# Tensor engine's start of layers 0 to 2 reordered (inner products of the first two units run first), and the last two blocks of the last unit of those layers drained one at a time on the Vector engine

A Trainium2 kernel in raw Bass, reviewed for correctness before it was run.

## The reference

~~~python
import numpy as np
import jax
import jax.numpy as jnp
def _softmax(x, axis=-1):
    return jax.nn.softmax(x, axis=axis)
def _gelu(x):
    return jax.nn.gelu(x, approximate=True)
def _silu(x):
    return jax.nn.silu(x)
def _sigmoid(x):
    return jax.nn.sigmoid(x)
def _layernorm(x, axis=-1, eps=1e-5):
    m = jnp.mean(x, axis=axis, keepdims=True)
    v = jnp.var(x, axis=axis, keepdims=True)
    return (x - m) / jnp.sqrt(v + eps)
def _scatter_add(tgt, idx, src, axis=0):
    return tgt.at[idx].add(src)
def _segment_sum(src, seg, n):
    return jax.ops.segment_sum(src, seg, n)
kernel_name = 'mk_conv_preact_d4_conv_nchw16_39d9e1'
def setup_inputs(seed: int = 0):
    np.random.seed(seed)
    _w = jnp.asarray
    def _rec_inputs():
        import jax
        import jax.numpy as jnp
        _gk = jax.random.key(seed)
        x = -7.109e-05 + 0.9999 * jax.random.normal(jax.random.fold_in(_gk, 1), (8, 16, 512, 512), jnp.float32)
        return x
    x = _rec_inputs()
    def _L0_conv_setup():
        import jax, jax.numpy as jnp
        import numpy as np
        B, C_IN, H, W = (16, 16, 512, 512)
        C_OUT, KH, KW = (16, 3, 3)
        N_EXPERTS = 3
        key = jax.random.key(seed)
        k1, k2, k3, k4 = jax.random.split(key, 4)
        x = jax.random.normal(k1, (B, C_IN, H, W), dtype=jnp.float32)
        fan_in = C_IN * KH * KW
        bound = np.sqrt(6.0 / fan_in)
        w_experts = jax.random.uniform(k2, (N_EXPERTS, C_OUT, C_IN, KH, KW), minval=-bound, maxval=bound, dtype=jnp.float32)
        bias = jnp.zeros((C_OUT,), dtype=jnp.float32)
        fc_bound = 1.0 / np.sqrt(C_IN)
        fc_w = jax.random.uniform(k3, (N_EXPERTS, C_IN), minval=-fc_bound, maxval=fc_bound, dtype=jnp.float32)
        fc_b = jnp.zeros((N_EXPERTS,), dtype=jnp.float32)
        return {'x': x, 'w_experts': w_experts, 'bias': bias, 'fc_w': fc_w, 'fc_b': fc_b}
    _L0_conv_all = _L0_conv_setup()
    _L0_conv_in = {k: v for k, v in _L0_conv_all.items() if k in ('w_experts', 'bias', 'fc_w', 'fc_b', )}
    del _L0_conv_all
    def _L1_conv_setup():
        import jax, jax.numpy as jnp
        import numpy as np
        K_SIZE = 3
        PAD = K_SIZE // 2
        def _diag_L(n, k):
            half = k // 2
            d = np.zeros(n, dtype=np.float32)
            d[:half] = 1.0
            d[n - half:] = 1.0
            if 2 * half < k:
                d[half] = 1.0
            return d
        def _circular_pad(w, H, W, k, p):
            w = jnp.roll(jnp.pad(jnp.flip(w, -1), ((0, 0), (0, 0), (0, 0), (0, W - k))), -p, axis=-1)
            w = jnp.roll(jnp.pad(jnp.flip(w, -2), ((0, 0), (0, 0), (0, H - k), (0, 0))), -p, axis=-2)
            return w
        key = jax.random.key(seed)
        kx, kw = jax.random.split(key)
        x = jax.random.normal(kx, (16, 16, 256, 256), dtype=jnp.float32)
        weight = jax.random.normal(kw, (16, 16, 3, 3), dtype=jnp.float32) * (2.0 / (16 * 9)) ** 0.5
        return {'x': x, 'weight': weight}
    _L1_conv_all = _L1_conv_setup()
    _L1_conv_in = {k: v for k, v in _L1_conv_all.items() if k in ('weight', )}
    del _L1_conv_all
    def _L2_conv_setup():
        import jax, jax.numpy as jnp
        import numpy as np
        K_SIZE = 3
        PAD = K_SIZE // 2
        def _diag_L(n, k):
            half = k // 2
            d = np.zeros(n, dtype=np.float32)
            d[:half] = 1.0
            d[n - half:] = 1.0
            if 2 * half < k:
                d[half] = 1.0
            return d
        def _circular_pad(w, H, W, k, p):
            w = jnp.roll(jnp.pad(jnp.flip(w, -1), ((0, 0), (0, 0), (0, 0), (0, W - k))), -p, axis=-1)
            w = jnp.roll(jnp.pad(jnp.flip(w, -2), ((0, 0), (0, 0), (0, H - k), (0, 0))), -p, axis=-2)
            return w
        key = jax.random.key(seed)
        kx, kw = jax.random.split(key)
        x = jax.random.normal(kx, (16, 16, 256, 256), dtype=jnp.float32)
        weight = jax.random.normal(kw, (16, 16, 3, 3), dtype=jnp.float32) * (2.0 / (16 * 9)) ** 0.5
        return {'x': x, 'weight': weight}
    _L2_conv_all = _L2_conv_setup()
    _L2_conv_in = {k: v for k, v in _L2_conv_all.items() if k in ('weight', )}
    del _L2_conv_all
    def _L3_conv_setup():
        import jax, jax.numpy as jnp
        import numpy as np
        KERNEL = 5
        PADDING = 2
        key = jax.random.key(seed)
        k1, k2 = jax.random.split(key)
        x = jax.random.normal(k1, (16, 16, 512, 512), dtype=jnp.float32)
        filter_w = jax.random.normal(k2, (16, 16, KERNEL), dtype=jnp.float32)
        return {'x': x, 'filter_w': filter_w}
    _L3_conv_all = _L3_conv_setup()
    _L3_conv_in = {k: v for k, v in _L3_conv_all.items() if k in ('filter_w', )}
    del _L3_conv_all
    return {
        "x": x,
        "L0_conv_w_experts": _L0_conv_in["w_experts"],
        "L0_conv_bias": _L0_conv_in["bias"],
        "L0_conv_fc_w": _L0_conv_in["fc_w"],
        "L0_conv_fc_b": _L0_conv_in["fc_b"],
        "L1_conv_weight": _L1_conv_in["weight"],
        "L2_conv_weight": _L2_conv_in["weight"],
        "L3_conv_filter_w": _L3_conv_in["filter_w"],
    }
def reference(x, L0_conv_w_experts, L0_conv_bias, L0_conv_fc_w, L0_conv_fc_b, L1_conv_weight, L2_conv_weight, L3_conv_filter_w):
    import jax
    import jax.numpy as jnp
    def _L0_conv_ref(x, w_experts, bias, fc_w, fc_b):
        import jax, jax.numpy as jnp
        import numpy as np
        B, C_IN, H, W = (16, 16, 512, 512)
        C_OUT, KH, KW = (16, 3, 3)
        N_EXPERTS = 3
        pooled = x.mean(axis=(2, 3))
        routing = jax.nn.softmax(pooled @ fc_w.T + fc_b, axis=1)
        kernels = jnp.einsum('bn,noihw->boihw', routing, w_experts)
        xp = jnp.pad(x, ((0, 0), (0, 0), (1, 1), (1, 1)), mode='reflect')
        def conv_one(xi, ki):
            return jax.lax.conv_general_dilated(xi[None], ki, window_strides=(1, 1), padding='VALID', dimension_numbers=('NCHW', 'OIHW', 'NCHW'))[0]
        out = jax.vmap(conv_one)(xp, kernels)
        return out + bias[None, :, None, None]
    def _L1_conv_ref(x, weight):
        import jax, jax.numpy as jnp
        import numpy as np
        K_SIZE = 3
        PAD = K_SIZE // 2
        def _diag_L(n, k):
            half = k // 2
            d = np.zeros(n, dtype=np.float32)
            d[:half] = 1.0
            d[n - half:] = 1.0
            if 2 * half < k:
                d[half] = 1.0
            return d
        def _circular_pad(w, H, W, k, p):
            w = jnp.roll(jnp.pad(jnp.flip(w, -1), ((0, 0), (0, 0), (0, 0), (0, W - k))), -p, axis=-1)
            w = jnp.roll(jnp.pad(jnp.flip(w, -2), ((0, 0), (0, 0), (0, H - k), (0, 0))), -p, axis=-2)
            return w
        B, Ci, H, W = x.shape
        k, p = (K_SIZE, PAD)
        w_pad = _circular_pad(weight, H, W, k, p)
        dL = jnp.asarray(np.outer(_diag_L(H, k), _diag_L(W, k)))
        Lw = jnp.fft.fft2(w_pad * dL)
        Kx = jnp.fft.ifft2(x, norm='ortho')
        z = jnp.einsum('oihw,bihw->bohw', Lw, Kx)
        y = jnp.fft.fft2(z, norm='ortho')
        return jnp.real(y).astype(x.dtype)
    def _L2_conv_ref(x, weight):
        import jax, jax.numpy as jnp
        import numpy as np
        K_SIZE = 3
        PAD = K_SIZE // 2
        def _diag_L(n, k):
            half = k // 2
            d = np.zeros(n, dtype=np.float32)
            d[:half] = 1.0
            d[n - half:] = 1.0
            if 2 * half < k:
                d[half] = 1.0
            return d
        def _circular_pad(w, H, W, k, p):
            w = jnp.roll(jnp.pad(jnp.flip(w, -1), ((0, 0), (0, 0), (0, 0), (0, W - k))), -p, axis=-1)
            w = jnp.roll(jnp.pad(jnp.flip(w, -2), ((0, 0), (0, 0), (0, H - k), (0, 0))), -p, axis=-2)
            return w
        B, Ci, H, W = x.shape
        k, p = (K_SIZE, PAD)
        w_pad = _circular_pad(weight, H, W, k, p)
        dL = jnp.asarray(np.outer(_diag_L(H, k), _diag_L(W, k)))
        Lw = jnp.fft.fft2(w_pad * dL)
        Kx = jnp.fft.ifft2(x, norm='ortho')
        z = jnp.einsum('oihw,bihw->bohw', Lw, Kx)
        y = jnp.fft.fft2(z, norm='ortho')
        return jnp.real(y).astype(x.dtype)
    def _L3_conv_ref(x, filter_w):
        import jax, jax.numpy as jnp
        import numpy as np
        KERNEL = 5
        PADDING = 2
        k = filter_w.shape[-1]
        kernel = filter_w[..., :, None] * jnp.eye(k, dtype=filter_w.dtype)
        out = jax.lax.conv_general_dilated(x, kernel, window_strides=(1, 1), padding=((PADDING, PADDING), (PADDING, PADDING)), dimension_numbers=('NCHW', 'OIHW', 'NCHW'))
        return out
    def _gn(v, G=8, eps=1e-5):
        B_, C_, H_, W_ = v.shape
        g = v.reshape(B_, G, C_ // G, H_, W_)
        m = jnp.mean(g, axis=(2, 3, 4), keepdims=True)
        s = jnp.var(g, axis=(2, 3, 4), keepdims=True)
        return ((g - m) / jnp.sqrt(s + eps)).reshape(v.shape)
    def _ln_c(v, eps=1e-6):
        m = jnp.mean(v, axis=1, keepdims=True)
        s = jnp.var(v, axis=1, keepdims=True)
        return (v - m) / jnp.sqrt(s + eps)
    def _ln_t(v, eps=1e-5):
        m = jnp.mean(v, axis=-1, keepdims=True)
        s = jnp.var(v, axis=-1, keepdims=True)
        return (v - m) / jnp.sqrt(s + eps)
    def _to_tokens(v):
        B_, C_, H_, W_ = v.shape
        return v.reshape(B_, C_, H_ * W_).transpose(0, 2, 1)
    def _from_tokens(t, like):
        B_, C_, H_, W_ = like.shape
        return t.transpose(0, 2, 1).reshape(B_, C_, H_, W_)
    x = x + _L0_conv_ref(_gn(x), L0_conv_w_experts, L0_conv_bias, L0_conv_fc_w, L0_conv_fc_b)
    x = x + _L1_conv_ref(_gn(x), L1_conv_weight)
    x = x + _L2_conv_ref(_gn(x), L2_conv_weight)
    x = x + _L3_conv_ref(_gn(x), L3_conv_filter_w)
    return x
_drawn_inputs = setup_inputs
def setup_inputs(seed=0):
    import zlib
    import numpy as np
    out = dict(_drawn_inputs(seed))
    spreads = {'L0_conv_bias': (0.0, 0.285), 'L0_conv_fc_b': (0.0, 0.307)}
    factors = {'L0_conv_fc_w': 198.039}
    for name, (base, spread) in spreads.items():
        noise = np.random.default_rng([zlib.crc32(name.encode()), seed]).standard_normal(out[name].shape)
        drawn = base * np.exp(spread * noise) if base else spread * noise
        out[name] = jnp.asarray(drawn.astype(out[name].dtype))
    for name, factor in factors.items():
        out[name] = (out[name] * factor).astype(out[name].dtype)
    return out
~~~

## The kernel before

This version passed the check below.

Parts that the change does not touch are left out, as marked.

~~~python
import concourse.bass as bass
from concourse import mybir
from contextlib import ExitStack
N_IMG, C, H, W = 8, 16, 512, 512
P = 128
ROWS = P // C
BLOCKS = 4
UNITS = H // (ROWS * BLOCKS)
Q = 32
LAYERS = 4
PAD = 2
WP = W + 2 * PAD
EARLY = 2
SLOTS = 4
HALF = BLOCKS // 2
TAPS = 3
EXPERTS = 3
SCRATCH = 4096
GROUP_EPS = 1e-5
SPLIT_SCALE = 64.0
SQUARE_COLS = 3 * TAPS * Q
DIAGONAL_COLS = 2 * TAPS * Q
OUTER, INNER = (0, 3), (1, 2)
SQUARE_PIECES = [(0, -1, 1, 0), (0, 0, 3, C), (1, 5, 3, 0), (1, 8, 1, 3 * C)]
DIAGONAL_PIECES = [(0, 0, -1), (0, 1, 0), (0, 2, 1), (0, 3, 2), (1, 0, 1), (1, 1, 2), (1, 2, 3), (1, 3, 4)]
def build(nc, x, experts, bands, averages, small, out):
    fp32, fp16 = mybir.dt.float32, mybir.dt.float16
    ALU, ACT, AX = mybir.AluOpType, mybir.ActivationFunctionType, mybir.AxisListType
    EXTRA = [0, 1, 1, 0]
    STEPS = [2 * UNITS + n for n in EXTRA]
    W_COLS = [SQUARE_COLS, SQUARE_COLS, SQUARE_COLS, DIAGONAL_COLS]
    SMALL_STEPS = (5 + 2 * EARLY) * LAYERS + 6 + sum(EXTRA)
    DMA = 16
    ctx = ExitStack()
    with ctx:
        def sb(name, shape, dt):
            return ctx.enter_context(nc.sbuf_tensor(name, shape, dt))
        def sem(name):
            return ctx.enter_context(nc.semaphore(name))
# ... lines 40 to 60 left out
        shift = sb("shift", [P, 1], fp32)
        zed = sb("zed", [P, EXPERTS], fp32)
        logits = sb("logits", [P, EXPERTS], fp32)
        top = sb("top", [P, 2], fp32)
        expd = sb("expd", [P, EXPERTS], fp32)
        total = sb("total", [P, 2], fp32)
        routing = sb("routing", [P, EXPERTS], fp32)
        psum = ctx.enter_context(nc.psum_tensor("psum", [P, 2, BLOCKS, W], fp32))
        fc_w, fc_b, bias = tiny[:, 0:EXPERTS], tiny[:, EXPERTS:2 * EXPERTS], tiny[:, 2 * EXPERTS:2 * EXPERTS + 1]
        mean_ps, var_ps, logit_ps = psum[:, 0, 0, 0:1], psum[:, 0, 1, 0:1], psum[:, 0, 2, 0:EXPERTS]
        waiting = [split[:, k, :, :, :].rearrange("p b s w -> p (b s w)")[:, 0:2 * BLOCKS * W].bitcast(fp32) for k in (2, 3)]
        stage = image[:, UNITS - 1, :, :].rearrange("p b w -> p (b w)")
        first_in = [sem(f"first_in{k}") for k in range(4)]
        x_in = [sem(f"x_in{k}") for k in range(4)]
        tail_in = [sem(f"unit{12 + k}_in") for k in range(4)]
        x_out = [sem(f"x_out{k}") for k in range(4)]
        moved = [sem("moved_14"), sem("moved_15")]
        windows_in = [sem(f"windows_in{k}") for k in range(4)]
        far_in = {k: sem(f"far_in{k}") for k in (0, 3)}
        row0_in = sem("row0_in")
        consts_in = sem("consts_in")
        bands_in = sem("bands_in")
        fixed_high = sem("fixed_high")
        fixed_low = sem("fixed_low")
        filled = sem("filled")
        high_done = sem("high_done")
        low_done = sem("low_done")
        split_done = sem("split_done")
        bias_done = sem("bias_done")
        conv_done = sem("conv_done")
        y_done = sem("y_done")
        stats_done = sem("stats_done")
        agg_done = sem("agg_done")
        mean_done = sem("mean_done")
        var_p_done = sem("var_p_done")
        var_done = sem("var_done")
        var_eps_done = sem("var_eps_done")
        root_done = sem("root_done")
        zed_done = sem("zed_done")
        logit_done = sem("logit_done")
        top_done = sem("top_done")
        exp_done = sem("exp_done")
        mixed_done = sem("mixed_done")
        mix_high = sem("mix_high")
        mix_low = sem("mix_low")
        dve_step = sem("dve_step")
        block = ctx.enter_context(nc.Block())
        def halves(img, layer, i, k, h):
            return img * (2 * LAYERS * UNITS) + i * 8 + (2 * layer * UNITS + 2 * k + h)
        def step_in_layer(layer, i, k, h):
            first_unit = isinstance(i, int) and i == 0 and k == 0
            return 2 * k + h + (0 if first_unit else EXTRA[layer])
        def step(img, layer, i, k, h):
            return img * sum(STEPS) + i * 8 + (sum(STEPS[:layer]) + step_in_layer(layer, i, k, h) + 1)
        def edge_step(img, layer):
            return img * sum(STEPS) + (sum(STEPS[:layer]) + 3)
        def scalars_step(layer):
            return 5 * (layer + 1) + sum(2 * EARLY + EXTRA[l] + (6 if l == 0 else 0) for l in range(layer))
        def far_side(layer, u, k):
            return None if layer == 3 and u > 0 else {0: -1, 3: 1}.get(k)
        def far_dmas(layer, u, k):
            return 0 if far_side(layer, u, k) is None else 2 if layer < 3 else 1
        def near_dmas(layer, u, k):
            of_own_run = 8
            return of_own_run + (1 if layer == 3 and k in (0, 3) and far_side(layer, u, k) is None else 0)
        def windows_level(img, layer, i, k, dmas=near_dmas):
            def up_to(l, n):
# ... lines 128 to 140 left out
        def image_block(i, k, b):
            return image[:, :, :, :].rearrange("p (i k) b w -> p i k b w", k=4)[:, bass.ds(i, 1), k, b, :]
        def image_half(i, k, h, n=HALF):
            v = image[:, :, :, :].rearrange("p u b w -> p (u b) w")
            return v[:, bass.ds(i * (4 * BLOCKS) + (k * BLOCKS + h * HALF), n), :]
        def runs(t, first, n, start, step_size, count, length):
            a = t[first:first + n]
            return bass.AP(a.tensor, a.offset + start, [[a.ap[0][0], n], [step_size, count], [1, length]])
        def sources(layer, u, k, side, first):
            at = lambda slot, b: (slot % SLOTS * BLOCKS + b) * (2 * WP)
            if side == 0:
# ... lines 152 to 169 left out
        def fetch_windows(engine, done, layer, u, k, side, far=False):
            slot = k % 2 * BLOCKS * 4 * WP
            def share(first):
                return [run for run in sources(layer, u, k, side, first)
                        if far == (run[1] == 1 and side == far_side(layer, u, k))]
            if layer < 3:
                for window, row, n_rows, into in SQUARE_PIECES:
                    if row // ROWS == side:
                        for part in range(2):
                            for b, n, t, first, at in share(row % ROWS * C):
                                engine.dma_start(runs(windows, into + part * 4 * C, n_rows * C, slot + (b * 4 + window) * WP, 4 * WP, n, WP),
                                                 runs(t, first, n_rows * C, at + part * WP, 2 * WP, n, WP)).then_inc(done, DMA)
            else:
                for window, g, quadrant in DIAGONAL_PIECES:
                    if quadrant // 4 == side:
# ... lines 185 to 187 left out
                        for b, n, t, first, at in share(quadrant % 4 * Q):
                            engine.dma_start(runs(windows, g * Q, Q, slot + (b * 4 + window * 2) * WP + c0, 4 * WP, n, WP + c1 - c0),
                                             runs(t, first, Q, at + c0 + skew + PAD, 2 * WP, n, WP + c1 - c0)).then_inc(done, DMA)
        @block.sync
        def _(sp):
# ... lines 193 to 195 left out
            def windows_step(img, layer, i, k, u):
                if u >= 2:
                    level = sp.to_reg(halves(img, layer, i, k - 1, 0))
                    sp.wait_ge(bands_in, DMA)
                    sp.wait_ge(conv_done, level)
                level = sp.to_reg(step(img, layer, i, k, 1))
                sp.wait_ge(bands_in, DMA)
                sp.wait_ge(split_done, level)
                fetch_windows(sp, windows_in[k], layer, u, k, 0)
                fetch_windows(sp, windows_in[k], layer, u, k, -1)
                if u < UNITS - 1 and far_side(layer, u, k) != 1:
                    level = sp.to_reg(step(img, layer, i, k + 1, 0))
                    sp.wait_ge(bands_in, DMA)
                    sp.wait_ge(split_done, level)
                fetch_windows(sp, windows_in[k], layer, u, k, 1)
            def store_step(img, i, k):
                level = sp.to_reg(halves(img, 3, i, k, 2))
                sp.wait_ge(bands_in, DMA)
                sp.wait_ge(y_done, level)
                store_unit(img, i, k)
            sp.dma_start(stage[:, 0:sum(W_COLS[1:])], bands).then_inc(bands_in, DMA)
            for u in range(UNITS):
# ... lines 218 to 220 left out
                if u == UNITS - 1:
                    sp.wait_ge(fixed_low, 3)
                for b in range(BLOCKS):
                    sp.dma_start(image_block(i, k, b), dram_rows(x, 0, i, k, b)).then_inc(first_in[k], DMA)
                if u == 3:
                    sp.dma_start(group_avg[:, :], averages).then_inc(consts_in, DMA)
                    sp.dma_start(tiny[:, :], small).then_inc(consts_in, DMA)
                    sp.dma_start(expert_w[:, :, :], experts).then_inc(consts_in, DMA)
            sp.wait_ge(filled, 1)
            with sp.Fori(0, N_IMG) as img:
                for layer in range(3):
# ... lines 232 to 256 left out
                with sp.If(img < N_IMG - 1):
                    for n, k in enumerate((2, 3)):
# ... lines 259 to 263 left out
                        sp.wait_ge(tail_in[k], level)
                        sp.dma_start(image[:, UNITS - 2 + n, :, :].rearrange("p b w -> p (b w)"), waiting[n]).then_inc(moved[n], DMA)
            for k in range(4):
                sp.wait_ge(x_out[k], x_level(N_IMG - 1, 3))
        @block.gpsimd
        def _(pool):
# ... lines 270 to 278 left out
            def pad_half(img, layer, i, k, h):
                level = pool.to_reg(step(img, layer, i, k, h))
                pool.wait_ge(filled, 1)
                pool.wait_ge(low_done, level)
                pad_columns(layer, split[:, k, HALF * h:HALF * h + HALF, :, :]).then_inc(split_done, 1)
            def far_step(img, layer, i, k, u):
                if u >= 2:
                    level = pool.to_reg(halves(img, layer, i, k - 1, 0))
                    pool.wait_ge(filled, 1)
                    pool.wait_ge(conv_done, level)
                if u == UNITS - 1 and EXTRA[layer]:
                    level = pool.to_reg(img * (2 * DMA) + layer * DMA)
                    pool.wait_ge(filled, 1)
                    pool.wait_ge(row0_in, level)
                if u == 0 and EXTRA[layer]:
# ... lines 294 to 296 left out
                else:
                    level = pool.to_reg(step(img, layer, i, k, 1))
                pool.wait_ge(filled, 1)
                pool.wait_ge(split_done, level)
                fetch_windows(pool, far_in[k], layer, u, k, far_side(layer, u, k), far=True)
            LOAD_LAG = 5
            def divmod_unit(i, k):
                return i + k // 4, k % 4
            def reload_step(img, i, k):
                with pool.If(img < N_IMG - 1):
                    level = pool.to_reg(x_level(img, i))
                    pool.wait_ge(filled, 1)
                    pool.wait_ge(x_out[k], level)
                    following = nc.s_assert_within(img + 1, 1, N_IMG - 1, skip_runtime_bounds_check_because="only images before the last come here")
# ... lines 311 to 319 left out
            nc.gpsimd.memset(ones[:, :], 1.0)
            nc.gpsimd.memset(minus_half[:, :], -0.5).then_inc(filled, 1)
            pool.wait_ge(filled, 1)
            inverse_root(1)
            with pool.Fori(0, N_IMG) as img:
                for layer in range(LAYERS):
# ... lines 326 to 329 left out
                    if EXTRA[layer]:
                        level = pool.to_reg(edge_step(img, layer))
                        pool.wait_ge(filled, 1)
                        pool.wait_ge(low_done, level)
                        pad_columns(layer, wrap[:, :, :]).then_inc(split_done, 1)
                    far_step(img, layer, 0, 0, 0)
                    for k in range(1, 4):
                        for h in range(2):
                            if layer == 0 and k >= 2:
                                level = pool.to_reg(step(img, layer, 0, k, h))
                                pool.wait_ge(filled, 1)
                                pool.wait_ge(high_done, level)
                                for col in (0, WP - 1):
                                    nc.gpsimd.memset(split[:, k, HALF * h:HALF * h + HALF, :, col:col + 1], 0.0)
                            pad_half(img, layer, 0, k, h)
                    def four_units(i, first):
                        for k in range(4):
                            for h in range(2):
# ... lines 348 to 363 left out
        def _(act):
            def normalize(into, source, partitions=slice(0, P)):
                return nc.scalar.activation(into, source, ACT.Identity, bias=shift[partitions, :], scale=scale[partitions, :])
            def high_half(img, layer, i, k, h):
                source = image_half(i, k, h)
                if not (isinstance(i, int) and i == 0 and k < EARLY):
                    act.wait_ge(low_done, step(img, layer, i, k, h) - 2)
                    normalize(normed[:, step_in_layer(layer, i, k, h) % 2, :, :], source)
                normalize(split[:, k, HALF * h:HALF * h + HALF, 0, PAD:PAD + W], source).then_inc(high_done, 1)
            def high_unit(img, layer, i, k):
                act.wait_ge(conv_done, halves(img, layer, i - 1, k, 2))
                if k == 3 and layer < 3:
                    act.wait_ge(far_in[0], windows_level(img, layer, i, 0, far_dmas))
                else:
                    act.wait_ge(windows_in[(k + 1) % 4], windows_level(img, layer, i - 1 if k < 3 else i, (k + 1) % 4))
                for h in range(2):
                    high_half(img, layer, i, k, h)
                if layer == 0:
                    add_bias(img, i, k)
            def add_bias(img, i, k):
# ... lines 384 to 390 left out
                whole = image_half(i, k, 0, BLOCKS)
                nc.scalar.activation(whole, whole, ACT.Identity, bias=bias, scale=1.0).then_inc(bias_done, 1)
            def load_tail(img):
                following = nc.s_assert_within(img + 1, 1, N_IMG - 1, skip_runtime_bounds_check_because="only images before the last come here")
                for k in (0, 2, 3, 1):
# ... lines 396 to 404 left out
                    for b in range(BLOCKS):
                        into = image_block(3, k, b) if k < 2 else waiting[k - 2][:, b * W:(b + 1) * W]
                        act.dma_start(into, dram_rows(x, following, 3, k, b)).then_inc(tail_in[k], DMA)
            act.wait_ge(bands_in, DMA)
            at = 0
            for layer in (1, 2, 3):
                nc.scalar.activation(weights[layer][:, 0, :], stage[:, at:at + W_COLS[layer]], ACT.Copy,
                                     scale=SPLIT_SCALE).then_inc(fixed_high, 1)
                at += W_COLS[layer]
            with act.Fori(0, N_IMG) as img:
# ... lines 415 to 445 left out
        def _(dve):
            done = [0]
            def early_normalize(img, layer, k, h, edge=None):
                partitions = slice(0, P) if edge is None else edge
                if edge is not None:
                    dve.wait_ge(low_done, edge_step(img, layer) - 2)
                    into, source = normed[edge, 0, 0, :], image[edge, UNITS - 1, BLOCKS - 1, :]
                else:
                    if k > 0:
                        dve.wait_ge(low_done, step(img, layer, 0, k, h) - 2)
                    into, source = normed[:, step_in_layer(layer, 0, k, h) % 2, :, :], image_half(0, k, h)
                nc.vector.tensor_scalar(into, source, scale[partitions, :], shift[partitions, :],
                                        ALU.mult, ALU.add).then_inc(dve_step, 1)
                done[0] += 1
                return img * SMALL_STEPS + done[0]
            def low_half(img, layer, i, k, h):
                dve.wait_ge(high_done, step(img, layer, i, k, h))
                nc.vector.tensor_tensor(split[:, k, HALF * h:HALF * h + HALF, 1, PAD:PAD + W],
                                        normed[:, step_in_layer(layer, i, k, h) % 2, :, :],
                                        split[:, k, HALF * h:HALF * h + HALF, 0, PAD:PAD + W],
                                        ALU.subtract).then_inc(low_done, 1)
            def early_half(img, layer, k, h):
                dve.wait_ge(dve_step, early_normalize(img, layer, k, h))
                low_half(img, layer, 0, k, h)
            def first_unit(img, layer):
                normalized = [early_normalize(img, layer, 0, h) for h in range(2)]
                for h in range(2):
                    dve.wait_ge(dve_step, normalized[h])
                    low_half(img, layer, 0, 0, h)
            def low_unit(img, layer, i, k):
                low_half(img, layer, i, k, 0)
                low_half(img, layer, i, k, 1)
            def statistics(i, k, h):
                v = stats[:, :, :, :].rearrange("p u b s -> p (u b) s")
                for b in range(HALF):
                    block_no = i * (4 * BLOCKS) + (k * BLOCKS + h * HALF + b)
                    last = nc.vector.bn_stats(v[:, bass.ds(block_no, 1), :].rearrange("p o s -> p (o s)"),
                                              image[:, :, :, :].rearrange("p u b w -> p (u b) w")[:, bass.ds(block_no, 1), :].rearrange("p o w -> p (o w)"))
                last.then_inc(stats_done, 1)
            def output_half(img, layer, i, k, h, ahead=None):
                dve.wait_ge(conv_done, halves(img, layer, i, k, h + 1))
                if layer == 0:
                    dve.wait_ge(bias_done, img * UNITS + i * 4 + (k + 1))
                x_half = image_half(i, k, h)
                nc.vector.scalar_tensor_tensor(x_half, psum[:, k % 2, HALF * h:HALF * h + HALF, :], 1.0 / SPLIT_SCALE ** 2,
                                               x_half, ALU.mult, ALU.add).then_inc(y_done, 1)
                if ahead is not None:
                    low_half(img, layer, *ahead, h)
                if layer < 3:
                    dve.wait_ge(y_done, halves(img, layer, i, k, h + 1))
                    statistics(i, k, h)
            def output_unit(img, layer, i, k, ahead=None):
                output_half(img, layer, i, k, 0, ahead)
                output_half(img, layer, i, k, 1, ahead)
            def next_statistics(img, *units):
                with dve.If(img < N_IMG - 1):
                    for i, k in units:
                        if isinstance(i, int) and i == 3:
                            dve.wait_ge(tail_in[k], tail_level(img))
                        else:
                            dve.wait_ge(x_in[k], x_in_level(img, i))
                        statistics(i, k, 0)
                        statistics(i, k, 1)
            def waiting_statistics(img):
                with dve.If(img < N_IMG - 1):
                    for n, k in enumerate((2, 3)):
                        dve.wait_ge(tail_in[k], tail_level(img))
                        for b in range(BLOCKS):
                            last = nc.vector.bn_stats(stats[:, UNITS - 2 + n, b, :], waiting[n][:, b * W:(b + 1) * W])
                            if b % HALF == HALF - 1:
                                last.then_inc(stats_done, 1)
            def last_statistics(img):
                with dve.If(img < N_IMG - 1):
                    dve.wait_ge(tail_in[1], tail_level(img))
                    statistics(3, 1, 0)
                    statistics(3, 1, 1)
                    level = dve.to_reg(halves(img, LAYERS, 4, 0, 0))
                    dve.wait_ge(consts_in, 3 * DMA)
                    dve.wait_ge(stats_done, level)
            def small(img, instruction):
                done[0] += 1
                instruction.then_inc(dve_step, 1)
                dve.wait_ge(dve_step, img * SMALL_STEPS + done[0])
            def partition_moments():
                nc.vector.bn_aggr(agg[:, :], stats[:, :, :, :].rearrange("p u b s -> p (u b s)")).then_inc(agg_done, 1)
            def partition_share(img, n):
                dve.wait_ge(mean_done, n)
                nc.vector.tensor_copy(mean[:, :], mean_ps)
                small(img, nc.vector.tensor_tensor(dev[:, :], agg[:, 0:1], mean_ps, ALU.subtract))
                nc.vector.scalar_tensor_tensor(var_p[:, :], dev[:, :], dev[:, :], agg[:, 1:2],
                                               ALU.mult, ALU.add).then_inc(var_p_done, 1)
            def add_eps(n):
                dve.wait_ge(var_done, n)
                nc.vector.tensor_scalar(var_eps[:, :], var_ps, GROUP_EPS, None, ALU.add).then_inc(var_eps_done, 1)
            def scalars(img, n):
                dve.wait_ge(root_done, n)
# ... lines 542 to 549 left out
            for layer in (1, 2, 3):
                dve.wait_ge(fixed_high, layer)
                nc.vector.scalar_tensor_tensor(weights[layer][:, 1, :], stage[:, at:at + W_COLS[layer]], SPLIT_SCALE,
                                               weights[layer][:, 0, :], ALU.mult, ALU.subtract).then_inc(fixed_low, 1)
                at += W_COLS[layer]
            for u in range(UNITS):
# ... lines 556 to 558 left out
                statistics(i, k, 1)
            dve.wait_ge(consts_in, 3 * DMA)
            dve.wait_ge(stats_done, 2 * UNITS)
            partition_moments()
            partition_share(0, 1)
            add_eps(1)
            scalars(0, 1)
            with dve.Fori(0, N_IMG) as img:
                for layer in range(LAYERS):
                    if layer > 0:
                        level = dve.to_reg(halves(img, layer, 4, 0, 0))
                        dve.wait_ge(consts_in, 3 * DMA)
                        dve.wait_ge(stats_done, level)
                        n = img * LAYERS + (layer + 1)
                        partition_moments()
# ... lines 574 to 576 left out
                    if layer == 0:
                        nc.vector.tensor_scalar(zed[:, :], fc_w, dev[:, :], scale[:, :], ALU.mult, ALU.mult).then_inc(zed_done, 1)
                        first_unit(img, layer)
                        dve.wait_ge(logit_done, img + 1)
                        small(img, nc.vector.scalar_tensor_tensor(logits[:, :], logit_ps, 1.0 / (SPLIT_SCALE * ROWS), fc_b,
                                                             ALU.mult, ALU.add))
                        small(img, nc.vector.reduce_max(top[:, 0:1], logits[:, :], AX.X))
                        nc.vector.tensor_scalar(top[:, 1:2], top[:, 0:1], -1.0, None, ALU.mult).then_inc(top_done, 1)
                        early_half(img, layer, 1, 0)
                        dve.wait_ge(exp_done, img + 1)
                        small(img, nc.vector.reciprocal(total[:, 1:2], total[:, 0:1]))
                        small(img, nc.vector.tensor_scalar(routing[:, :], expd[:, :], total[:, 1:2], SPLIT_SCALE, ALU.mult, ALU.mult))
                        small(img, nc.vector.tensor_scalar(mixed_w[:, :], expert_w[:, 0, :], routing[:, 0:1], None, ALU.mult))
                        small(img, nc.vector.scalar_tensor_tensor(mixed_w[:, :], expert_w[:, 1, :], routing[:, 1:2], mixed_w[:, :],
                                                             ALU.mult, ALU.add))
                        nc.vector.scalar_tensor_tensor(mixed_w[:, :], expert_w[:, 2, :], routing[:, 2:3], mixed_w[:, :],
                                                       ALU.mult, ALU.add).then_inc(mixed_done, 1)
                        dve.wait_ge(mix_high, img + 1)
                        nc.vector.tensor_tensor(weights[0][:, 1, :], mixed_w[:, :], weights[0][:, 0, :],
                                                ALU.subtract).then_inc(mix_low, 1)
                        early_half(img, layer, 1, 1)
                    else:
                        first_unit(img, layer)
                        if EXTRA[layer]:
                            edge = slice(3 * Q, 4 * Q)
                            dve.wait_ge(dve_step, early_normalize(img, layer, 0, 0, edge))
                            dve.wait_ge(high_done, edge_step(img, layer))
                            nc.vector.tensor_tensor(wrap[edge, 1, PAD:PAD + W], normed[edge, 0, 0, :],
                                                    wrap[edge, 0, PAD:PAD + W], ALU.subtract).then_inc(low_done, 1)
                        early_half(img, layer, 1, 0)
                        early_half(img, layer, 1, 1)
                    low_unit(img, layer, 0, 2)
                    def four_units(i, first):
                        for k in range(4):
                            output_unit(img, layer, i, k, (i, 3) if k == 0 else (i + 1, k - 1))
                            if layer == 3 and (k >= 3 or not first):
                                next_statistics(img, (i, k - 3) if k >= 3 else (i - 1, k + 1))
                    four_units(0, True)
                    with dve.Fori(1, 3) as i:
                        four_units(i, False)
                    output_unit(img, layer, 3, 0, (3, 3))
                    if layer < 3:
                        for k in range(1, 4):
                            output_unit(img, layer, 3, k)
                next_statistics(img, (2, 1))
                output_unit(img, 3, 3, 1)
                next_statistics(img, (2, 2), (2, 3), (3, 0))
                output_unit(img, 3, 3, 2)
                waiting_statistics(img)
                output_unit(img, 3, 3, 3)
                last_statistics(img)
                n = img * LAYERS + (LAYERS + 1)
                partition_moments()
                partition_share(img, n)
                add_eps(n)
                scalars(img, n)
                assert done[0] == 5 + SMALL_STEPS
        @block.tensor
        def _(pe):
            PRODUCTS = ((0, 0), (0, 1), (1, 0))
            def inner_products(layer, k, b, q):
                w = weights[layer][:, :, :].rearrange("p s (m t n) -> p s m t n", m=3, n=Q)
                return [(w[:, w_part, q, t, :], split[:, k, b, x_part, PAD + t - 1:PAD + t - 1 + W])
                        for t in range(TAPS) for w_part, x_part in PRODUCTS]
            def outer_products(layer, k, b, q):
                w = weights[layer][:, :, :].rearrange("p s (m t n) -> p s m t n", m=3, n=Q)
                return [(w[:, w_part, 0, t, :], windows[:, k % 2, b, OUTER.index(q), PAD + t - 1:PAD + t - 1 + W])
                        for t in range(TAPS) for w_part in range(2)]
            def diagonal_products(k, b, q):
                w = weights[3][:, :, :].rearrange("p s (m t n) -> p s m t n", m=2, n=Q)
                first = 3 - 2 * (q % 2)
                return [(w[:, w_part, q % 2, t, :], windows[:, k % 2, b, q // 2 * 2 + x_part, first + t - 1:first + t - 1 + W])
                        for t in range(TAPS) for w_part, x_part in PRODUCTS]
            def multiply(k, b, products):
                last = None
                for n in range(max(len(p) for p in products.values())):
                    for q, p in products.items():
                        if n < len(p):
                            last = nc.tensor.matmul(psum[Q * q:Q * q + Q, k % 2, b, :], *p[n], start=(n == 0), stop=(n == len(p) - 1),
                                                    tile_position=(0, Q * q), skip_group_check=True)
                return last
            def conv_unit(img, layer, i, k):
                first_unit = isinstance(i, int) and i == 0 and k == 0
                for h in range(2):
                    if not (isinstance(i, int) and i == 0 and k < 2):
                        pe.wait_ge(y_done, halves(img, layer, i, k - 2, h + 1))
                    if first_unit and layer < 3:
                        pe.wait_ge(split_done, step(img, layer, i, k, h))
                        for b in range(HALF * h, HALF * h + HALF):
                            multiply(k, b, {q: inner_products(layer, k, b, q) for q in INNER})
                if not first_unit and layer < 3:
                    pe.wait_ge(split_done, step(img, layer, i, k, 1))
                pe.wait_ge(windows_in[k], windows_level(img, layer, i, k))
                if far_side(layer, 0 if first_unit else 4 + k, k) is not None:
                    pe.wait_ge(far_in[k], windows_level(img, layer, i, k, far_dmas))
                for h in range(2):
                    for b in range(HALF * h, HALF * h + HALF):
                        if layer == 3:
                            products = {q: diagonal_products(k, b, q) for q in range(4)}
                        else:
                            products = {q: outer_products(layer, k, b, q) for q in OUTER}
                            if not first_unit:
                                products.update({q: inner_products(layer, k, b, q) for q in INNER})
                        last = multiply(k, b, products)
                    last.then_inc(conv_done, 1)
            pe.wait_ge(filled, 1)
            pe.wait_ge(consts_in, 3 * DMA)
            pe.wait_ge(fixed_low, 3)
            def group_averages(n):
                pe.wait_ge(agg_done, n)
                nc.tensor.matmul(mean_ps, group_avg[:, :], agg[:, 0:1], start=True, stop=True).then_inc(mean_done, 1)
                pe.wait_ge(var_p_done, n)
                nc.tensor.matmul(var_ps, group_avg[:, :], var_p[:, :], start=True, stop=True).then_inc(var_done, 1)
            group_averages(1)
            with pe.Fori(0, N_IMG) as img:
                for layer in range(LAYERS):
                    if layer == 0:
                        pe.wait_ge(zed_done, img + 1)
                        nc.tensor.matmul(logit_ps, ones[:, :], zed[:, :], start=True, stop=True).then_inc(logit_done, 1)
                        pe.wait_ge(mix_low, img + 1)
                    else:
                        group_averages(img * LAYERS + (layer + 1))
                    pe.wait_ge(dve_step, img * SMALL_STEPS + scalars_step(layer))
                    for k in range(4):
                        conv_unit(img, layer, 0, k)
                    with pe.Fori(1, 4) as i:
                        for k in range(4):
                            conv_unit(img, layer, i, k)
                pe.wait_ge(y_done, halves(img, 3, 3, 3, 0))
                group_averages(img * LAYERS + (LAYERS + 1))
                pe.wait_ge(y_done, halves(img, 3, 3, 3, 2))
def lay_out(L0_conv_w_experts, L0_conv_bias, L0_conv_fc_w, L0_conv_fc_b, L1_conv_weight, L2_conv_weight, L3_conv_filter_w):
    import numpy as np
    def window(w):
        m = np.zeros((2, 4, C, TAPS, 2, C), np.float32)
        for out_row in range(2):
            for kh in range(3):
                m[:, out_row + kh, :, :, out_row, :] = w[:, :, kh, :].transpose(1, 2, 0)
        return m.reshape(P, TAPS * Q)
    def inner(w, q):
        m = np.zeros((ROWS, C, TAPS, 2, C), np.float32)
        for out_row in range(2):
            for kh in range(3):
                m[2 * q + out_row + kh - 1, :, :, out_row, :] = w[:, :, kh, :].transpose(1, 2, 0)
        return m.reshape(P, TAPS * Q)
    def square(w):
        return np.concatenate([window(w)] + [inner(w, q) for q in INNER], axis=1)
    def diagonal(f):
        m = np.zeros((4, 2, C, 2, TAPS, 2, C), np.float32)
        for g in range(4):
            for row in range(2):
                for place in range(2):
                    for out_row in range(2):
                        tap = 2 * (g - 1 - place) + row - out_row
                        if -2 <= tap <= 2:
# ... lines 732 to 745 left out
def kernel(x, L0_conv_w_experts, L0_conv_bias, L0_conv_fc_w, L0_conv_fc_b, L1_conv_weight, L2_conv_weight, L3_conv_filter_w):
# ... lines 747 to 754 left out
    aps = [nc.dram_tensor(n, a.shape, mybir.dt.from_np(a.dtype), kind="ExternalInput").ap() for n, a in arrays.items()]
    out = nc.dram_tensor("out", (N_IMG, C, H, W), mybir.dt.float32, kind="ExternalOutput").ap()
# ... lines 757 to 760 left out
~~~

## The change

The change shortens the gaps at layer boundaries. At the start of layers 0 to 2 the tensor engine now runs the inner-quadrant products of units 0 and 1 straight from `split`, so it has work while the row windows are still being fetched. At the end of those layers the Vector engine drains block 2 of the last unit as soon as that block's products finish, signalled by `third_done`, while block 3 is still being multiplied. Three waits at the head of the tensor program are dropped because later waits already imply them.

~~~diff
--- before.py
+++ after.py
@@ -87,8 +87,10 @@
         low_done = sem("low_done")
         split_done = sem("split_done")
         bias_done = sem("bias_done")
         conv_done = sem("conv_done")
+        third_done = sem("third_done")
+        y_third_done = sem("y_third_done")
         y_done = sem("y_done")
         stats_done = sem("stats_done")
         agg_done = sem("agg_done")
         mean_done = sem("mean_done")
@@ -496,8 +498,27 @@
                     statistics(i, k, h)
             def output_unit(img, layer, i, k, ahead=None):
                 output_half(img, layer, i, k, 0, ahead)
                 output_half(img, layer, i, k, 1, ahead)
+            def last_blocks(img, layer):
+                for b in (2, 3):
+                    if b == 2:
+                        dve.wait_ge(third_done, img * 12 + (4 * layer + 4))
+                    else:
+                        dve.wait_ge(conv_done, halves(img, layer, 3, 3, 2))
+                    if layer == 0:
+                        dve.wait_ge(bias_done, img * UNITS + UNITS)
+                    x_block = image[:, UNITS - 1, b, :]
+                    output = nc.vector.scalar_tensor_tensor(x_block, psum[:, 1, b, :], 1.0 / SPLIT_SCALE ** 2,
+                                                            x_block, ALU.mult, ALU.add)
+                    if b == 2:
+                        output.then_inc(y_third_done, 1)
+                        dve.wait_ge(y_third_done, img * 3 + (layer + 1))
+                        nc.vector.bn_stats(stats[:, UNITS - 1, b, :], x_block)
+                    else:
+                        output.then_inc(y_done, 1)
+                        dve.wait_ge(y_done, halves(img, layer, 3, 3, 2))
+                        nc.vector.bn_stats(stats[:, UNITS - 1, b, :], x_block).then_inc(stats_done, 1)
             def next_statistics(img, *units):
                 with dve.If(img < N_IMG - 1):
                     for i, k in units:
                         if isinstance(i, int) and i == 3:
@@ -615,10 +636,12 @@
                     with dve.Fori(1, 3) as i:
                         four_units(i, False)
                     output_unit(img, layer, 3, 0, (3, 3))
                     if layer < 3:
-                        for k in range(1, 4):
-                            output_unit(img, layer, 3, k)
+                        output_unit(img, layer, 3, 1)
+                        output_unit(img, layer, 3, 2)
+                        output_half(img, layer, 3, 3, 0)
+                        last_blocks(img, layer)
                 next_statistics(img, (2, 1))
                 output_unit(img, 3, 3, 1)
                 next_statistics(img, (2, 2), (2, 3), (3, 0))
                 output_unit(img, 3, 3, 2)
@@ -654,35 +677,35 @@
                         if n < len(p):
                             last = nc.tensor.matmul(psum[Q * q:Q * q + Q, k % 2, b, :], *p[n], start=(n == 0), stop=(n == len(p) - 1),
                                                     tile_position=(0, Q * q), skip_group_check=True)
                 return last
-            def conv_unit(img, layer, i, k):
-                first_unit = isinstance(i, int) and i == 0 and k == 0
+            def inner_unit(img, layer, k):
                 for h in range(2):
-                    if not (isinstance(i, int) and i == 0 and k < 2):
+                    pe.wait_ge(split_done, step(img, layer, 0, k, h))
+                    for b in range(HALF * h, HALF * h + HALF):
+                        multiply(k, b, {q: inner_products(layer, k, b, q) for q in INNER})
+            def conv_unit(img, layer, i, k, with_inner=True):
+                first = isinstance(i, int) and i == 0
+                if not (first and k < 2):
+                    for h in range(2):
                         pe.wait_ge(y_done, halves(img, layer, i, k - 2, h + 1))
-                    if first_unit and layer < 3:
-                        pe.wait_ge(split_done, step(img, layer, i, k, h))
-                        for b in range(HALF * h, HALF * h + HALF):
-                            multiply(k, b, {q: inner_products(layer, k, b, q) for q in INNER})
-                if not first_unit and layer < 3:
+                if with_inner and layer < 3:
                     pe.wait_ge(split_done, step(img, layer, i, k, 1))
                 pe.wait_ge(windows_in[k], windows_level(img, layer, i, k))
-                if far_side(layer, 0 if first_unit else 4 + k, k) is not None:
+                if far_side(layer, 0 if first and k == 0 else 4 + k, k) is not None:
                     pe.wait_ge(far_in[k], windows_level(img, layer, i, k, far_dmas))
-                for h in range(2):
-                    for b in range(HALF * h, HALF * h + HALF):
-                        if layer == 3:
-                            products = {q: diagonal_products(k, b, q) for q in range(4)}
-                        else:
-                            products = {q: outer_products(layer, k, b, q) for q in OUTER}
-                            if not first_unit:
-                                products.update({q: inner_products(layer, k, b, q) for q in INNER})
-                        last = multiply(k, b, products)
-                    last.then_inc(conv_done, 1)
-            pe.wait_ge(filled, 1)
-            pe.wait_ge(consts_in, 3 * DMA)
-            pe.wait_ge(fixed_low, 3)
+                for b in range(BLOCKS):
+                    if layer == 3:
+                        products = {q: diagonal_products(k, b, q) for q in range(4)}
+                    else:
+                        products = {q: outer_products(layer, k, b, q) for q in OUTER}
+                        if with_inner:
+                            products.update({q: inner_products(layer, k, b, q) for q in INNER})
+                    last = multiply(k, b, products)
+                    if b % HALF == HALF - 1:
+                        last.then_inc(conv_done, 1)
+                    elif layer < 3 and k == 3 and b == 2:
+                        last.then_inc(third_done, 1)
             def group_averages(n):
                 pe.wait_ge(agg_done, n)
                 nc.tensor.matmul(mean_ps, group_avg[:, :], agg[:, 0:1], start=True, stop=True).then_inc(mean_done, 1)
                 pe.wait_ge(var_p_done, n)
@@ -696,10 +719,13 @@
                         pe.wait_ge(mix_low, img + 1)
                     else:
                         group_averages(img * LAYERS + (layer + 1))
                     pe.wait_ge(dve_step, img * SMALL_STEPS + scalars_step(layer))
+                    if layer < 3:
+                        inner_unit(img, layer, 0)
+                        inner_unit(img, layer, 1)
                     for k in range(4):
-                        conv_unit(img, layer, 0, k)
+                        conv_unit(img, layer, 0, k, with_inner=k >= 2)
                     with pe.Fori(1, 4) as i:
                         for k in range(4):
                             conv_unit(img, layer, i, k)
                 pe.wait_ge(y_done, halves(img, 3, 3, 3, 0))
~~~

## The check

The check is the build for the chip, then a run in the instruction-level simulator with its race detector on. The run must end, and the outputs must be finite and agree with the reference within bounds. The ways it can end:

A. it passes
B. a data race: two accesses to the same memory (SBUF, PSUM or DRAM) that nothing orders, a PSUM bank conflict among them
C. a semaphore race: a wait that different increments can meet, or an increment or clear that is not ordered with a wait and can change what the wait sees
D. deadlock or hang: instructions wait on each other for ever, whether the build finds the cycle, the simulator stops, or the run times out
E. NaN or inf turns up in an output or on the way
F. wrong values: finite, but they differ from the reference by more than the check allows
G. a read of memory that was never written or still holds another tile's data, or an access out of bounds
H. the build refuses the kernel: no space, an operand or instruction that the hardware rules do not allow, or a check of the builder such as low-precision accumulation
I. the chip stops the program with an error

## The review, before the run

**Removed waits (least trusted place).** The tensor program no longer waits on `filled`, `consts_in` or `fixed_low`. Each one needs another path.
- `group_avg`: the first use is `group_averages(1)`, behind `agg_done` >= 1. The Vector engine passes `dve.wait_ge(consts_in, 3 * DMA)` before `partition_moments()`, so all three loads have landed.
- `weights[1..3]`: part 0 is written by ScalarE, and the Vector engine waits `fixed_high` for each layer. It writes part 1 itself, earlier in its in-order stream than the `bn_aggr` that raises `agg_done`.
- `ones`: read only by the logit matmul, behind `zed_done`. `zed` comes after `scalars(0, 1)`, which waits `root_done`. GpSimd raises that in `inverse_root(1)`, after its own `pool.wait_ge(filled, 1)`.

All three orders survive by transitivity. The old code already relied on such chains, as in ScalarE to Vector to `fixed_low`.

**PSUM parity 1 written early.** `inner_unit(img, layer, 1)` writes `psum[:, 1, b]` before unit 0 finishes. The last reader is the drain of unit 15.
- For layers 1 and 2, `agg_done` follows the `stats_done` wait for the whole previous layer. The in-order Vector engine has therefore finished reading blocks 2 and 3.
- For layer 0 of a later image, the loop ends with `pe.wait_ge(y_done, halves(img, 3, 3, 3, 2))`.

Parity 0 holds the statistics. They are guarded by the unchanged `dve_step` wait, and `logit_ps` by `mix_low`.

**Accumulation groups.** Inner groups use quadrants 1 and 2, outer groups 0 and 3. As the Trainium skill's PSUM page states, a starting matmul clears the bits only in the quadrants it writes. Outer starts in unit 1 therefore leave the finished inner sums alone. Unit 0 already worked this way. The order of sums within each quadrant is unchanged.

**Split reads.** `inner_unit` waits `split_done` at `step(img, layer, 0, k, h)` for both halves of units 0 and 1, so `with_inner=False` may skip that wait. Layer 3 never calls `inner_unit`, and its products ignore `with_inner`.

**Deadlock.** Unit 0 now also needs the second half of unit 1's split. On the Vector engine `early_half(..., 1, 1)` precedes the first `output_unit`. GpSimd pads unit 1 after a `far_step` with u = 0, which skips its `conv_done` wait. SP's `conv_done` waits begin at u = 2. No cycle appears.

**Counts.**
- `third_done`: four per layer (k = 3, i = 0..3), three layers, 12 per image. The wait is `img * 12 + (4 * layer + 4)`, which is exactly the fourth of that layer.
- `y_third_done`: one per layer, 3 per image; the wait is `img * 3 + (layer + 1)`.
- `conv_done`: still two per unit, at b = 1 and b = 3. The `elif` at b = 2 cannot coincide with these.
- `y_done` and `stats_done`: `output_half(..., 3, 3, 0)` gives one and block 3 gives one, still 32 per layer. `halves(img, layer, 3, 3, 2)` is `img*128 + 32*layer + 32`, as required.
- Each new semaphore has a single incrementing engine.

**Last unit.** Block 2 is read from bank `psum[:, 1, 2]` while the tensor engine writes bank `psum[:, 1, 3]`, so there is no bank conflict. `third_done` sits on the last matmul of block 2, and matmuls complete in order. `conv_unit` waited `split_done` for both halves first, so ScalarE's normalisation reads of `image` are over before the in-place update. In layer 0 `bias_done` >= `img * UNITS + UNITS` equals the old level. `bn_stats` of block 2 waits `y_third_done`. The unsignalled statistics are covered by the later `stats_done` increment on the same engine.

**Window and split reuse.** The gates still use `conv_done`, which still comes after the reads it protects.

**Shapes and limits.** `x_block`, the PSUM slice and the `stats` slice are plain two-dimensional views like existing ones. Two more semaphores fit in the 256 on the core, of which some are reserved. A few extra register expressions are a small build risk.

Chances: A 91%, B 3%, C 1%, D 2%, E 0.5%, F 1%, G 0.5%, H 1%, I 0%.

Forecast: A

## The result

The version passed the check.

## Why

The run ended clean, with finite outputs inside the bounds. No run with a part left out is shown, so the reasons below come from the code.

**Three waits removed from the tensor program.** The first matmul still stands behind `pe.wait_ge(agg_done, n)`. The Vector engine raises `agg_done` only after `dve.wait_ge(consts_in, 3 * DMA)`, so `group_avg` has landed. It also ran `dve.wait_ge(fixed_high, layer)` for each of the three layers and wrote the low parts of the weights before its `bn_aggr`. The sync engine holds the load of the last unit behind `sp.wait_ge(fixed_low, 3)`, and that unit's statistics count in `dve.wait_ge(stats_done, 2 * UNITS)`. `ones` is read behind `zed_done`, which follows `dve.wait_ge(root_done, n)`, and GpSimd calls `inverse_root(1)` after its own wait on `filled`. Had the first matmul read a constant with no such chain behind it, dropping the wait would have left a read that nothing orders.

**Early writes into PSUM parity 1.** `inner_unit(img, layer, 1)` writes the banks that the previous layer's last unit used. In layers 1 and 2 it follows `group_averages`. Before that layer's `agg_done`, the Vector engine has waited `y_third_done` for block 2 and `y_done` for block 3. For the next image the loop ends with `pe.wait_ge(y_done, halves(img, 3, 3, 3, 2))`. By the code, placing `inner_unit` above `group_averages` in those layers would have been a deadlock: its `split_done` wait needs data made with the layer's new scale and shift, and those come from the averages that `group_averages` computes.

**Split sums.** The inner products start groups in quadrants 1 and 2, and the later outer products start theirs in 0 and 3. A start clears accumulate bits only in the quadrants it writes, so the waiting sums survive. `with_inner=k >= 2` agrees with the two `inner_unit` calls. With `k >= 3`, unit 2 would have drained whatever its inner quadrants held before.

**Split readiness.** `conv_unit` skips the `split_done` wait for units 0 and 1, but `inner_unit` waits both halves of each. In layers 1 and 2 the wrapped row takes step 3, so unit 1 waits for steps 4 and 5 of the layer, which is the order in which GpSimd pads.

**Counts.** `third_done` rises at `k == 3 and b == 2` in four trips of each of three layers, so 12 per image. The wait `img * 12 + (4 * layer + 4)` is met only by the fourth of its layer. Without `layer < 3` there would be 16 per image. Image 1 would then find its layer 0 wait for 16 already met, and nothing would keep it from reading block 2 while its products were being written. `y_third_done` rises three times per image. `y_done` and `stats_done` stay at 32 per layer, because block 2 raises neither.

**Early drain.** The Vector engine reads `psum[:, 1, 2, :]` while the tensor engine writes block 3, which is another bank. The in-place update of `image` follows ScalarE's read through `high_done`, `low_done`, `split_done` and the matmuls. The level that tells others the unit is finished still comes after both blocks.

**A wait that moved.** In layers 0 to 2 the tensor engine now waits for both halves of unit 1's split before unit 0's outer products. In the printed code nothing on that path waits for unit 0's products: the Vector engine runs `early_half(img, layer, 1, 1)` before its first `output_unit`, and GpSimd's `far_step` with u = 0 skips its `conv_done` wait. The `y_done` waits did not move: the old loop issued products between its two passes only in unit 0, which has no such wait.

The evidence does not settle whether the change saves time. Parts of the ScalarE, sync and GpSimd programs are left out, so other waiters there rest on the pass alone.

## On a chip

Not run on a chip. The split of one bank between inner and outer sums rests on the Trainium skill's "PSUM — Partial Sum Buffer", which reports from trn2 silicon that groups in different quadrants of a bank are independent and that accesses to different banks run clean. Nothing shown measures whether the reordering is faster.

## The review in hindsight

The forecast was right. What decided it was following each removed wait to a later one, as in "`group_avg`: the first use is `group_averages(1)`, behind `agg_done` >= 1", together with the exact totals for `third_done`, `y_done` and `stats_done`.

Its deadlock paragraph picked the wait that did move, unit 1's split ahead of unit 0's outer products, and the printed code bears it out. The two `y_done` waits in `conv_unit` needed no line: the old loop also passed both before any product of a unit that has them.

For the low parts of the weights the review leaned on the Vector engine's program order. The visible `sp.wait_ge(fixed_low, 3)` before the last unit's load was a stronger link to quote.

## What to carry to other kernels

When a change deletes a wait, name the first access it protected and follow the remaining waits back from there to the writer. When work is moved ahead of other work, find the last reader of its destination and check that the same guard still stands in front of it. A semaphore raised in every trip but awaited only after the last needs its total per outer loop counted, including which layers raise it. A wait moved earlier also needs its own check for a cycle.
